# A change to a kernel

A Trainium2 kernel in raw Bass. Each change is traced through the code before it is run; then its result is given, and at the end why.

## The inputs

From the reference program:

~~~python
kernel_name = 'mk_adj_resnorm_d2_adj_r2_3a7ebd'
_drawn_inputs = setup_inputs
def setup_inputs(seed: int=0):
    np.random.seed(seed)
    _w = jnp.asarray
    def _rec_inputs():
        import jax
        import jax.numpy as jnp
        _gk = jax.random.key(seed)
        x = 7.22e-05 + 1 * jax.random.normal(jax.random.fold_in(_gk, 1), (16, 512, 128), jnp.float32)
        _a = jax.random.bernoulli(jax.random.fold_in(_gk, 2), 0.03125, (512, 512))
        _a = jnp.logical_or(_a, jnp.swapaxes(_a, -1, -2))
        _a = jnp.logical_or(_a, jnp.eye(512, dtype=bool))
        _af = _a.astype(jnp.float32)
        _af = _af * jax.random.uniform(jax.random.fold_in(_gk, 3), (512, 512), jnp.float32, 0.05, 0.000976562)
        adj = _af
        return (x, adj)
    x, adj = _rec_inputs()
    def _L0_gnn_setup():
        import jax, jax.numpy as jnp
        import numpy as np
        N_STEPS = 8
        SPATIAL_SCALE = 1.0
        key = jax.random.key(seed)
        ks = jax.random.split(key, 6)
        B, N, D = (32, 512, 128)
        x = jax.random.normal(ks[0], (B, N, D), dtype=jnp.float32)
        adj_mx = jax.random.uniform(ks[1], (N, N), dtype=jnp.float32) / N
        alpha_train = jnp.ones((N,), dtype=jnp.float32)
        w = jnp.eye(D, dtype=jnp.float32) + 0.01 * jax.random.normal(ks[2], (D, D), dtype=jnp.float32)
        d = jax.random.uniform(ks[3], (D,), dtype=jnp.float32)
        fc_in_w = jax.random.normal(ks[4], (D, D), dtype=jnp.float32) * (1.0 / np.sqrt(D))
        fc_in_b = jnp.zeros((D,), dtype=jnp.float32)
        return {'x': x, 'adj_mx': adj_mx, 'alpha_train': alpha_train, 'w': w, 'd': d, 'fc_in_w': fc_in_w, 'fc_in_b': fc_in_b, 'vt': 0}
    _L0_gnn_all = _L0_gnn_setup()
    _L0_gnn_in = {k: v for k, v in _L0_gnn_all.items() if k in ('alpha_train', 'w', 'd', 'fc_in_w', 'fc_in_b')}
    del _L0_gnn_all
    def _L1_gnn_setup():
        import jax, jax.numpy as jnp
        import numpy as np
        B, N, IN_DIM, OUT_DIM, H = (2, 2048, 128, 128, 4)
        HEAD_DIM = OUT_DIM // H
        EDGE_P = 0.01
        key = jax.random.key(seed)
        k1, k2, k3 = jax.random.split(key, 3)
        h = jax.random.normal(k1, (B, N, IN_DIM), dtype=jnp.float32)
        W = jax.random.normal(k2, (IN_DIM, 3 * OUT_DIM), dtype=jnp.float32) / np.sqrt(IN_DIM)
        adj = (jax.random.uniform(k3, (N, N)) < EDGE_P).astype(jnp.float32)
        adj = jnp.maximum(adj, jnp.eye(N, dtype=jnp.float32))
        return {'h': h, 'W': W, 'adj': adj}
    _L1_gnn_all = _L1_gnn_setup()
    _L1_gnn_in = {k: v for k, v in _L1_gnn_all.items() if k in ('W',)}
    del _L1_gnn_all
    return {'x': x, 'adj': adj, 'L0_gnn_alpha_train': _L0_gnn_in['alpha_train'], 'L0_gnn_w': _L0_gnn_in['w'], 'L0_gnn_d': _L0_gnn_in['d'], 'L0_gnn_fc_in_w': _L0_gnn_in['fc_in_w'], 'L0_gnn_fc_in_b': _L0_gnn_in['fc_in_b'], 'L1_gnn_W': _L1_gnn_in['W']}
def setup_inputs(seed=0):
    import zlib
    import numpy as np
    out = dict(_drawn_inputs(seed))
    spreads = {'L0_gnn_alpha_train': (1.0, 0.2), 'L0_gnn_fc_in_b': (0.0, 0.1)}
    factors = {}
    for name, (base, spread) in spreads.items():
        noise = np.random.default_rng([zlib.crc32(name.encode()), seed]).standard_normal(out[name].shape)
        drawn = base * np.exp(spread * noise) if base else spread * noise
        out[name] = jnp.asarray(drawn.astype(out[name].dtype))
    for name, factor in factors.items():
        out[name] = (out[name] * factor).astype(out[name].dtype)
    return out
~~~

## The kernel

This version passes the check below. Parts that the changes do not touch are left out, as marked.

~~~python
from contextlib import ExitStack
import concourse.bass as bass
from concourse import mybir
F32 = mybir.dt.float32
F32R = mybir.dt.float32r
ALU = mybir.AluOpType
ACT = mybir.ActivationFunctionType
# ... lines 8 to 18 stand in the diff
HD = D // H
SCALE = HD ** -0.5
EPS = 1e-5
NEG = -1e30
SLOT = D + 2
RS = STEPS + 1
PW = 3
# ... lines 26 to 57 stand in the diff
    ("PV", 0, 0), ("PV", 1, 0), ("PV", 2, 0), ("PV", 3, 0), ("OT", 0, 0),
    ("TR", 0, 0), ("TR", 0, 1), ("TR", 0, 2), ("TR", 0, 3),
    ("S", 2, 0), ("S", 2, 1), ("LN1B", 0, 0), ("S", 2, 2), ("S", 2, 3), ("CB", 0, 0),
    ("X1T", 0, 0),
    ("TR", 1, 0), ("TR", 1, 1), ("TR", 1, 2), ("TR", 1, 3),
    ("Q", 1, 0), ("S", 3, 0), ("S", 3, 1), ("S", 3, 2), ("QL", 1, 0), ("S", 3, 3), ("K", 2, 0),
    ("LN2A", 0, 0), ("KL", 2, 0),
    ("TR", 2, 0), ("TR", 2, 1), ("TR", 2, 2), ("TR", 2, 3), ("LN2B", 0, 0),
    ("TR", 3, 0), ("TR", 3, 1), ("TR", 3, 2), ("TR", 3, 3), ("V", 3, 0),
    ("S0", 0, 0), ("S0", 0, 1), ("S0", 0, 2), ("S0", 0, 3),
# ... lines 68 to 77 stand in the diff
END_KINDS = ("PV", "OT", "CB", "LN2A", "LN2B")
MPB = 4
def events(j, horner, prep, att, end):
    late = att and not horner
    for kind, n, i in LATE_EVENTS if late else EVENTS:
# ... lines 83 to 106 stand in the diff
    with ExitStack() as ctx:
        def sb(name, shape, dt=F32):
            return ctx.enter_context(nc.sbuf_tensor(name, shape, dt))
        def sem(name):
            return ctx.enter_context(nc.semaphore(name))
        ident = sb("ident", [P, P])
# ... lines 113 to 119 stand in the diff
        dcol = sb("dcol", [P, 1])
        dclip = sb("dclip", [P, 1])
# ... lines 122 to 133 stand in the diff
        qh = sb("qh", [P, N], F32R)
        ql = sb("ql", [P, N], F32R)
        kh = sb("kh", [P, N], F32R)
        kl = sb("kl", [P, N], F32R)
        Qs = sb("Qs", [P, H, N], F32R)
        Ks = sb("Ks", [P, H, N], F32R)
        sel = Ks[:, 0:PW, 0:P]
        spread = Ks[:, PW, 0:D]
        V = sb("V", [P, 2, NT, D])
# ... lines 143 to 148 left out
        ET = sb("ET", [P, H, NT, N])
# ... lines 150 to 153 left out
        y = sb("y", [P, NT, D])
        stats = sb("stats", [P, 2, NT, 6])
        mv = sb("mv", [P, 2, NT, 2])
# ... lines 157 to 166 stand in the diff
        psS = [bank("psS0"), bank("psS1")]
        psE = [bank("psE0"), bank("psE1")]
        psO = bank("psO")
        psM = bank("psM")
        R_BANKS = [psL[0], psL[1], psO]
        P_BANKS = psS + psE
# ... lines 173 to 188 left out
        p_hi = sem("p_hi")
        p_lo = sem("p_lo")
        pt_mm = sem("pt_mm")
# ... lines 192 to 203 stand in the diff
        x_high = sem("x_high")
        x_split = sem("x_split")
        x1_done = sem("x1_done")
# ... lines 207 to 228 left out
        def f(ap):
            return ap.bitcast(F32)
        def e_bank(horner, i):
# ... lines 232 to 239 stand in the diff
        out_v = out.rearrange("b (t p) d -> p b t d", p=P)
        block = ctx.enter_context(nc.Block())
        @block.sync
        def _(sp):
            sp.dma_start(w_sb[:, :], w).then_inc(in_w, 16)
            sp.dma_start(dcol[:, :], d.rearrange("(p a) -> p a", a=1)).then_inc(in_w, 16)
            sp.dma_start(alph[:, :], alpha.rearrange("(t p) -> p t", p=P),
                         allow_slow_non_contiguous=True).then_inc(in_alpha, 16)
            for t in range(NT):
                sp.dma_start(adj_sb[:, t, :], adj[t * P:(t + 1) * P, :]).then_inc(in_adj[t], 16)
# ... lines 250 to 262 stand in the diff
                                 y[:, :, :].rearrange("p (o t) d -> p o t d", o=1)).then_inc(y_out, 16)
                def stack(dst, parts, h):
                    rows = slice(h * HD, (h + 1) * HD)
                    for r, part in enumerate(parts):
                        sp.dma_start(f(dst[r * HD:(r + 1) * HD, h, :]),
                                     f(part[rows, :])).then_inc(stacked[h], 16)
                if end and (horner or not prep):
                    store()
                if prep:
                    for h in range(H):
                        if attend:
                            sp.wait_ge(s_mm, s_unit(it - ATT, h, NT))
                        if h == 0:
                            sp.wait_ge(m_ev, MPB * (it - PREP) + 2)
                        stack(Qs, (qh, ql, qh), h)
                        if h == 0:
                            sp.wait_ge(m_ev, MPB * (it - PREP) + 3)
                        stack(Ks, (kh, kh, kl), h)
                        if not horner and h == 1:
                            store()
            run_iterations(sp, iteration)
            sp.wait_ge(y_out, 16 * B + Y_FREE)
        @block.gpsimd
        def _(pool):
            nc.gpsimd.memset(ident[:, :], 0.0).then_inc(c_ident, 1)
# ... lines 288 to 290 left out
            nc.gpsimd.memset(Rst[:, 1, 1:RS + 1, :], 0.0).then_inc(c_pool, 1)
            nc.gpsimd.memset(Rst[:, 0, 2:RS + 1, :], 0.0)
            nc.gpsimd.memset(Rst[:, 0, 1, D + 1:SLOT], 0.0).then_inc(c_pool, 1)
            nc.gpsimd.memset(Rst[:, :, 0, :], 0.0).then_inc(c_pool, 1)
# ... lines 295 to 300 left out
            for i in range(PW):
                nc.gpsimd.memset(f(sel[:, i, :]).rearrange("p (h r) -> p h r", r=QUAD)[:, 0:3, i:RS:PW],
                                 1.0).then_inc(c_pool, 1)
            for t in range(NT):
# ... lines 305 to 315 stand in the diff
                                        ALU.pow).then_inc(root[which], 1)
            def iteration(g, j, horner, prep, attend, end):
                it = g * IPG + j
                if prep:
                    inverse_root(0, it - PREP)
                if end:
                    inverse_root(1, it - END)
                if prep:
                    pool.wait_ge(x1_done, it - PREP + 1)
                    if end:
# ... lines 326 to 334 stand in the diff
            act.wait_ge(in_alpha, 16)
            nc.scalar.activation(rate[:, :], alph[:, :], ACT.Tanh, scale=0.5).then_inc(c_act, 1)
            for t in range(NT):
                act.wait_ge(p_sb, t + 1)
                nc.scalar.activation(Ph[:, t, :], P_sb[:, t, :], ACT.Copy).then_inc(p_hi, 1)
            def power_high(i, m):
                act.wait_ge(pt_mm, i * NT + m + 1)
                nc.scalar.activation(PTh[:, i, m, :], P_BANKS[m][:, :], ACT.Copy).then_inc(pt_hi, 1)
# ... lines 343 to 363 stand in the diff
            def high(bank_ap, dst):
                return nc.scalar.activation(dst, bank_ap, ACT.Copy)
            def exponential(a, parity, h, i, fresh):
                s = s_unit(a, h, i)
                act.wait_ge(s_max, s + 1)
                if not fresh:
                    act.wait_ge(t_mm, s_unit(a, h - 1, 0))
                nc.scalar.activation(E[:, h % 2, i, :], Sm[:, i % 2, :], ACT.Exp, scale=-1.0,
                                     bias=negmax[:, h * NT + i:h * NT + i + 1],
                                     accum_out=sums[:, parity, h * NT + i:h * NT + i + 1]).then_inc(s_exp, 1)
            def iteration(g, j, horner, prep, attend, end):
                it = g * IPG + j
# ... lines 376 to 400 stand in the diff
                    elif kind in ("Q", "K"):
                        act.wait_ge(m_mm, MPB * p + n + 1)
                        if kind == "Q":
                            for h in range(H):
                                act.wait_ge(stacked[h], 6 * 16 * p)
                        dst = {"Q": qh, "K": kh}[kind]
                        high(psM[:, :], dst[:, :]).then_inc(m_hi, 1)
                    elif kind == "V":
                        act.wait_ge(m_mm, MPB * p + n + 1)
                        nc.scalar.activation(V[:, j, :, :], psM[:, :].rearrange("p (t d) -> p t d", d=D),
                                             ACT.Copy).then_inc(m_ev, 1)
# ... lines 412 to 415 left out
                    elif kind == "TR" and i % 2 == 0:
                        act.wait_ge(t_mm, s_unit(a, n, i) + 1)
                        nc.scalar.activation(ET[:, n, i, :], e_bank(horner, i)[:, :], ACT.Copy).then_inc(t_ev[0], 1)
                    elif kind == "OT":
                        act.wait_ge(o_mm, e + 1)
                        nc.scalar.activation(oT[:, :], psO[:, :], ACT.Copy).then_inc(o_ev, 1)
            run_iterations(act, iteration)
        @block.tensor
        def _(pe):
            mm = nc.tensor.matmul
            def repeated(ap, times):
                return bass.AP(ap.tensor, ap.offset, [list(ap.ap[0]), [0, times], list(ap.ap[-1])])
            pe.wait_ge(c_ident, 2)
            pe.wait_ge(in_w, 32)
            nc.tensor.transpose(psM[:, 0:D], w_sb[:, :], ident[:, :]).then_inc(c_pe, 1)
            pe.wait_ge(c_vec, 3)
            mm(psM[:, 0:D], wdT[:, :], wT[:, :], start=True, stop=True).then_inc(c_pe, 1)
            def recurrence(t):
                pe.wait_ge(rec_ev, t + 1)
                for c in range(t // 3 + 1):
                    k0, k1 = 3 * c, min(3 * c + 3, t + 1)
                    last = mm(R_BANKS[c][:, 0:(k1 - k0) * SLOT], Qm[:, :],
                              Rst[:, t % 2, 1 + k0:1 + k1, :], start=True, stop=True)
                last.then_inc(rec_mm, 1)
            def power(i, m):
# ... lines 441 to 444 left out
                pe.wait_ge(pt_lo, NT * (i - 1) + m + 1)
                for left, right, ready, count in ((Ph, PTh, None, 0), (Ph, PTl, pt_lo, NT * i),
                                                  (Pl, PTh, p_lo, NT)):
                    if m == 0 and ready is not None:
                        pe.wait_ge(ready, count)
                    for k in range(NT):
                        last = mm(P_BANKS[m][:, :], left[:, k, at], right[:, i - 1, k, :],
                                  start=left is Ph and right is PTh and k == 0, stop=left is Pl and k == NT - 1)
                last.then_inc(pt_mm, 1)
            for t in range(NT):
                pe.wait_ge(p_sb, t + 1)
                for m in range(NT):
                    last = nc.tensor.transpose(P_BANKS[m][:, t * P:(t + 1) * P],
                                               P_sb[:, t, m * P:(m + 1) * P], ident[:, :])
                    if t == NT - 1:
                        last.then_inc(pt_mm, 1)
# ... lines 461 to 471 left out
            for i in range(PW):
                for k in range(NT if i else 1):
                    for part in (PTh, PTl) if i else (spread,):
                        last = mm(psM[0:3 * QUAD, :], sel[:, i, 0:3 * QUAD],
                                  part[:, i - 1, k, :] if i else repeated(part[:, :], N // D),
                                  start=i == 0, stop=i == PW - 1 and k == NT - 1 and part is PTl)
            last.then_inc(bias_mm, 1)
            pe.wait_ge(bias_in, 2)
            for c in range(3):
                for q in range(4 * c, min(4 * c + 4, RS)):
                    last = nc.tensor.transpose(R_BANKS[c][:, (q - 4 * c) * D:(q - 4 * c + 1) * D],
                                               Rst[:, STEPS % 2, 1 + q, 0:D], ident[:, :])
                last.then_inc(rt_mm, 1)
            pe.wait_ge(bias_lo, 1)
            for q in range(BLK):
# ... lines 487 to 533 stand in the diff
                    pe.wait_ge(stacked[h], 6 * 16 * (a + 1))
                if not fresh or i >= 2:
                    pe.wait_ge(s_max, s - 1)
                mm(psS[i % 2][:, :], Qs[0:KS, h, i * P:(i + 1) * P], Ks[0:KS, h, :],
                   start=True, stop=True).then_inc(s_mm, 1)
            def iteration(g, j, horner, prep, attend, end):
                it = g * IPG + j
                a, p, e = it - ATT, it - PREP, it - END
                for kind, n, i in events(j, horner, prep, attend, end):
# ... lines 543 to 568 stand in the diff
                            last = nc.tensor.transpose(psM[:, t * P:(t + 1) * P], x1[:, t, :], ident[:, :])
                        last.then_inc(m_mm, 1)
                    elif kind in ("Q", "K"):
                        cols = slice(0, D) if kind == "Q" else slice(D, 2 * D)
                        mm(psM[:, :], W_sb[:, cols], x1T[:, :], start=True, stop=True).then_inc(m_mm, 1)
                    elif kind == "V":
                        cols = slice(2 * D, 3 * D)
                        for t in range(NT):
                            nodes = slice(t * P, (t + 1) * P)
                            last = mm(psM[:, nodes], x1T[:, nodes], W_sb[:, cols], start=True, stop=True)
                        last.then_inc(m_mm, 1)
# ... lines 580 to 583 left out
                    elif kind == "TR":
                        r = s_unit(a, n, i)
                        if i == 0:
                            pe.wait_ge(s_exp, s_unit(a, n, NT))
                        evacuated = (a * H + n) * (NT // 2) + i // 2
# ... lines 589 to 595 stand in the diff
                            last = nc.tensor.transpose(e_bank(horner, i)[:, t * P:(t + 1) * P],
                                                       E[:, n % 2, t, i * P:(i + 1) * P], ident[:, :])
                        last.then_inc(t_mm, 1)
                    elif kind == "PV":
# ... lines 600 to 604 left out
                        for h in range(H):
                            rows = slice(h * HD, (h + 1) * HD)
                            last = mm(psO[rows, :], V[:, j, n, rows], ET[:, h, n, :],
                                      start=n == 0, stop=n == NT - 1)
                        if n == NT - 1:
                            last.then_inc(o_mm, 1)
                    elif kind == "CB":
                        pe.wait_ge(o_ev, e + 1)
                        for t in range(NT):
                            last = nc.tensor.transpose(psO[:, t * P:(t + 1) * P],
                                                       oT[:, t * P:(t + 1) * P], ident[:, :])
                        last.then_inc(c_mm, 1)
            run_iterations(pe, iteration)
        @block.vector
        def _(dve):
            V_ = nc.vector
            dve.wait_ge(in_w, 32)
            V_.tensor_scalar(dclip[:, :], dcol[:, :], 0.0, 1.0, ALU.max, ALU.min).then_inc(c_vec, 1)
            dve.wait_ge(c_pe, 1)
            dve.wait_ge(c_vec, 1)
            V_.tensor_copy(wT[:, :], psM[:, 0:D]).then_inc(c_vec, 1)
            V_.tensor_scalar(wdT[:, :], psM[:, 0:D], dclip[:, 0:1], None, ALU.mult).then_inc(c_vec, 1)
# ... lines 627 to 630 left out
            V_.tensor_scalar(decay_ident[:, :], ident[:, :], 1.0 - DT, None, ALU.mult).then_inc(c_vec, 1)
# ... lines 632 to 636 left out
            V_.tensor_scalar(nrate[:, :], rate[:, :], -DT / 4, -DT / 4, ALU.mult, ALU.add).then_inc(r_done, 1)
            dve.wait_ge(r_done, 1)
            V_.tensor_scalar(rate[:, :], nrate[:, :], -1.0, None, ALU.mult).then_inc(r_done, 1)
            def recurrence(t):
# ... lines 641 to 648 left out
                V_.tensor_copy(Rst[:, new, 2 + t, :], Rst[:, old, 1 + t, :]).then_inc(rec_ev, 1)
            def power_low(i, m):
                dve.wait_ge(pt_hi, i * NT + m + 1)
                V_.tensor_tensor(PTl[:, i, m, :], P_BANKS[m][:, :], f(PTh[:, i, m, :]),
                                 ALU.subtract).then_inc(pt_lo, 1)
# ... lines 654 to 681 left out
            V_.tensor_tensor(last_r[:, 1, 0:D], last_r[:, 1, 0:D], ident[:, :], ALU.add).then_inc(bias_in, 1)
            dve.wait_ge(bias_hi, 1)
            V_.tensor_tensor(Wst[QUAD:2 * QUAD, :], psM[QUAD:2 * QUAD, :], f(Wst[QUAD:2 * QUAD, :]),
                             ALU.subtract).then_inc(bias_lo, 1)
            dve.wait_ge(bias_hi, 2)
            V_.tensor_tensor(rb[2 * QUAD:3 * QUAD, :, :], psM[2 * QUAD:3 * QUAD, 0:BLK * D].rearrange(
                "p (q d) -> p q d", d=D), f(rb[2 * QUAD:3 * QUAD, :, :]), ALU.subtract).then_inc(bias_lo, 1)
# ... lines 689 to 695 stand in the diff
                return V_.tensor_tensor(dst, bank_ap, f(hi), ALU.subtract)
            def moments(which, count, src):
                s = ln[which]
                for t in range(NT):
                    ins = V_.bn_stats(stats[:, which, t, :], src(t))
                ins.then_inc(s, 1)
                dve.wait_ge(s, 3 * count + 1)
                carry_waits(dve, dve_passed)
                for t in range(NT):
                    ins = V_.bn_aggr(mv[:, which, t, :], stats[:, which, t, :])
                ins.then_inc(s, 1)
                dve.wait_ge(s, 3 * count + 2)
                V_.tensor_scalar(var[:, which, :], mv[:, which, :, 1], EPS, None, ALU.add).then_inc(s, 1)
            def normalise(which, count, src, dst):
                dve.wait_ge(root[which], count + 1)
                for t in range(NT):
                    ins = V_.tensor_scalar(dst(t), src(t), mv[:, which, t, 0:1],
                                           rstd[:, which, t:t + 1], ALU.subtract, ALU.mult)
                return ins
            def maximum(a, h, i, fresh):
# ... lines 716 to 721 left out
                V_.tensor_tensor_reduce(out=Sm[:, i % 2, :], in0=psS[i % 2][:, :], in1=mask[:, i, :],
                                        scale=-SCALE, scalar=3e38, op0=ALU.add, op1=ALU.min,
                                        accum_out=negmax[:, at:at + 1]).then_inc(s_max, 1)
            def iteration(g, j, horner, prep, attend, end):
# ... lines 726 to 743 stand in the diff
                        h_, l_ = {"QL": (qh, ql), "KL": (kh, kl)}[kind]
                        low(psM[:, :], h_[:, :], l_[:, :]).then_inc(m_ev, 1)
                    elif kind == "S":
                        maximum(a, n, i, False)
                    elif kind == "S0":
                        maximum(p, n, i, not attend)
                    elif kind == "TR" and i % 2 == 1:
                        dve.wait_ge(t_mm, s_unit(a, n, i) + 1)
                        V_.tensor_copy(ET[:, n, i, :], e_bank(horner, i)[:, :]).then_inc(t_ev[1], 1)
                    elif kind == "CB":
                        V_.reciprocal(rec[:, :], sums[:, j, :]).then_inc(r_done, 1)
                        dve.wait_ge(c_mm, e + 1)
                        dve.wait_ge(r_done, 6 + e + 1)
                        r_b = bass.AP(rec, 0, [list(rec[:, :].ap[0]), [1, NT], [NT, H], [0, HD]])
                        V_.tensor_tensor(
                            att[:, :, :].rearrange("p t (h d) -> p t h d", h=H),
                            psO[:, :].rearrange("p (t h d) -> p t h d", h=H, d=HD),
                            r_b, ALU.mult).then_inc(c_ev, 1)
                    elif kind == "LN2A":
                        dve.wait_ge(x1_kept, e + 1)
                        dve.wait_ge(c_ev, e + 1 + C_FREE)
                        V_.tensor_tensor(att[:, :, :], att[:, :, :], x1res[:, j, :, :], ALU.add).then_inc(z_done, 1)
                        dve.wait_ge(z_done, e + 1)
                        moments(1, e, lambda t: att[:, t, :])
                    elif kind == "LN2B":
                        dve.wait_ge(y_out, 16 * e + Y_FREE)
                        normalise(1, e, lambda t: att[:, t, :], lambda t: y[:, t, :]).then_inc(y_done, 1)
# ... lines 771 to 787 left out
~~~

## The check

Each version is built for the chip and then run in the instruction-level simulator with its race detector on. The run must end, and the outputs must be finite and agree with the reference within bounds. A version can fail by a data race, a semaphore race, a deadlock, NaN or inf, wrong values, a read of memory that it has not written, or a refusal by the build. The simulator fills memory that was never written with NaN and refuses most reads of bytes that still belong to an earlier tile. The race detector takes semaphore waits and drains, with what follows from them, as order. Queue order serves between TensorE's matmuls and transposes, except in the row-tile case below; on another engine it does not order a compute instruction's write after an earlier compute instruction's read, whatever the distance. It also counts as data races, when nothing orders them, two engines on one PSUM bank and 32-partition quadrant, reads included; two matmuls from different row tiles of one tiling mode into one bank and quadrant; and two Pool instructions in which different Q7 cores both read or both write the same 16 partitions, the cores being counted from each operand's start partition. A wait on an engine's compute instruction covers its earlier compute instructions. Most reads of SBUF or PSUM bytes last written under another tensor's name are refused, padding included.

## Change 1, to the kernel above

~~~diff
--- before.py
+++ after.py
@@ -8,11 +8,8 @@
 B, N, D = 16, 512, 128
 P = 128
 NT = N // P
-GB = 2
-GD = GB * D
-TU = N // GD
-UPS = NT // TU
-NG = B // GB
+IPG = 2
+NG = B // IPG
 STEPS = 8
 DT = 1.0 / STEPS
 H = 4
@@ -26,32 +23,32 @@
 BLK = RS // PW
 QUAD = 32
 KS = 3 * HD
-IPG = GB
-PREP = IPG
-ATT = IPG + 1
-END = IPG + 2
-U_X, U_Z, U_C = 0, GB, PW * GB
-U_B = U_C + UPS
-UPG = U_B + (BLK - 1) * UPS
-EPB = UPG // 2
+PREP, ATT, END = 1, 2, 3
+L0_UNITS = (("XT", 0), ("Z", 1), ("Z", 2), ("C", 2), ("YT", 0), ("J", 0), ("YT", 1), ("J", 1), ("UT", 0))
+L0_BANK = (0, 1, 0, 1, 1, 0, 0, 1, 0)
+L0_SPLIT = (("XT", 0), ("Z", 1), ("Z", 2), ("YT", 0), ("YT", 1))
+UPB = len(L0_UNITS)
+HPB = len(L0_SPLIT)
+EPB = (L0_BANK.count(0), L0_BANK.count(1))
 EVENTS = [
-    ("HORNER", 0, 0), ("PV", 0, 0), ("PV", 1, 0), ("PV", 2, 0), ("PV", 3, 0),
-    ("TR", 0, 0), ("TR", 0, 1), ("S", 1, 0), ("S", 1, 1), ("LN1A", 0, 0),
+    ("HORNER", 0, 0), ("PV", 0, 0), ("PV", 1, 0), ("PV", 2, 0), ("PV", 3, 0), ("LN1A", 0, 0),
     ("HORNER", 1, 0),
-    ("TR", 0, 2), ("TR", 0, 3), ("S", 1, 2), ("S", 1, 3), ("OT", 0, 0), ("LN1B", 0, 0),
+    ("TR", 0, 0), ("TR", 0, 1), ("S", 1, 0), ("S", 1, 1), ("OT", 0, 0),
     ("HORNER", 2, 0),
+    ("TR", 0, 2), ("TR", 0, 3), ("S", 1, 2), ("S", 1, 3), ("LN1B", 0, 0),
+    ("HORNER", 3, 0),
     ("TR", 1, 0), ("TR", 1, 1), ("S", 2, 0), ("S", 2, 1), ("CB", 0, 0),
-    ("HORNER", 3, 0), ("X1T", 0, 0),
+    ("HORNER", 4, 0), ("X1T", 0, 0),
     ("TR", 1, 2), ("TR", 1, 3), ("S", 2, 2), ("S", 2, 3), ("LN2A", 0, 0),
-    ("HORNER", 4, 0), ("Q", 1, 0), ("QL", 1, 0),
+    ("HORNER", 5, 0), ("Q", 1, 0), ("QL", 1, 0),
     ("TR", 2, 0), ("TR", 2, 1), ("S", 3, 0), ("S", 3, 1), ("LN2B", 0, 0),
-    ("HORNER", 5, 0), ("K", 2, 0), ("KL", 2, 0),
-    ("TR", 2, 2), ("TR", 2, 3), ("S", 3, 2), ("S", 3, 3),
-    ("HORNER", 6, 0),
+    ("HORNER", 6, 0), ("K", 2, 0), ("KL", 2, 0),
+    ("HORNER", 7, 0),
+    ("TR", 2, 2), ("TR", 2, 3), ("S", 3, 2), ("S", 3, 3), ("V", 3, 0),
+    ("HORNER", 8, 0),
     ("TR", 3, 0), ("TR", 3, 1), ("S0", 0, 0), ("S0", 0, 1),
-    ("HORNER", 7, 0), ("V", 3, 0),
     ("TR", 3, 2), ("TR", 3, 3), ("S0", 0, 2), ("S0", 0, 3),
-    ("HORNER", 8, 0),
+    ("HORNER", 9, 0),
 ]
 LATE_EVENTS = [
     ("S", 1, 0), ("S", 1, 1), ("LN1A", 0, 0), ("S", 1, 2), ("S", 1, 3),
@@ -68,10 +65,8 @@
     ("S0", 1, 0), ("S0", 1, 1), ("S0", 1, 2), ("S0", 1, 3),
 ]
 HORNER = [
-    [[("XT", 0)], [("XT", 1), ("Z", 0)], [("Z", 1)], [("Z", 2)], [("Z", 3)],
-     [("C", 0)], [("C", 1)], [], [("BC", 0)]],
-    [[], [("BM", 0)], [("BC", 1)], [("BM", 1)], [("BC", 2), ("XS", 0), ("XS", 1)], [("BM", 2)],
-     [("BC", 3)], [], [("BM", 3)]],
+    [("XT", 0), ("Z", 1)], [("Z", 2)], [("C", 2)], [("C", 1)], [("YT", 0)], [("XS", 0), ("J", 0)], [("C", 0)],
+    [("YT", 1)], [("J", 1)], [("UT", 0)],
 ]
 PREP_KINDS = ("LN1A", "LN1B", "X1T", "Q", "QL", "K", "KL", "V", "S0")
 ATT_KINDS = ("TR", "S")
@@ -83,24 +78,23 @@
         if late and kind == "S" and n == 1 and not (prep and j == 0):
             continue
         if kind == "HORNER":
-            for piece, m in HORNER[j][n] if horner else ():
+            for piece, m in HORNER[n] if horner else ():
                 yield piece, m, 0
         elif prep and kind in PREP_KINDS or att and kind in ATT_KINDS or end and kind in END_KINDS:
             yield kind, n, i
 def run_iterations(eng, iteration):
-    for j in range(IPG):
-        iteration(0, j, True, False, False, False)
-    for j in range(IPG):
-        iteration(1, j, True, True, j > 0, False)
+    iteration(0, 0, True, False, False, False)
+    iteration(0, 1, True, True, False, False)
+    iteration(1, 0, True, True, True, False)
+    iteration(1, 1, True, True, True, True)
     with eng.Fori(2, NG - 1) as g:
         for j in range(IPG):
             iteration(g, j, True, True, True, True)
     for j in range(IPG):
         iteration(NG - 1, j, True, True, True, True)
-    for j in range(IPG):
-        iteration(NG, j, False, True, True, True)
-    iteration(NG + 1, 0, False, False, True, True)
-    iteration(NG + 1, 1, False, False, False, True)
+    iteration(NG, 0, False, True, True, True)
+    iteration(NG, 1, False, False, True, True)
+    iteration(NG + 1, 0, False, False, False, True)
 def carry_waits(eng, passed):
     eng.sem_inc(passed, 1)
 def gnn_kernel(nc, x, adj, alpha, w, d, fc_w, fc_b, w_qkv, out):
@@ -113,7 +107,8 @@
         mask = sb("mask", [P, NT, N])
         PTh = sb("PTh", [P, PW, NT, N], F32R)
         PTl = sb("PTl", [P, PW, NT, N], F32R)
-        R = sb("R", [P, RS, D])
+        Rh = sb("Rh", [P, RS, D], F32R)
+        Rl = sb("Rl", [P, RS, D], F32R)
         rb = sb("rb", [P, BLK, D], F32R)
         Wst = sb("Wst", [P, N], F32R)
         W_sb = sb("W_sb", [P, 3 * D])
@@ -122,12 +117,15 @@
         alph = sb("alph", [P, NT])
         rate = sb("rate", [P, NT])
         nrate = sb("nrate", [P, NT])
-        xin = sb("xin", [P, GB, NT, D])
-        zT = sb("zT", [P, PW, GB, N])
-        Yh = sb("Yh", [P, 2, NT, GD], F32R)
-        Yl = sb("Yl", [P, 2, NT, GD], F32R)
-        Xh, Xl = (bass.AP(part, 0, [[2 * NT * GD, P], [NT * D, GB], [D, NT], [1, D]]) for part in (Yh, Yl))
-        u = sb("u", [P, NT, GD])
+        xin = sb("xin", [P, 2, NT, D])
+        z = sb("z", [P, 2, PW, N], F32R)
+        zh, zl = z[:, 0], z[:, 1]
+        Xh = sb("Xh", [P, NT, D], F32R)
+        Xl = sb("Xl", [P, NT, D], F32R)
+        Yh = sb("Yh", [P, NT, D], F32R)
+        Yl = sb("Yl", [P, NT, D], F32R)
+        YT = sb("YT", [P, N])
+        u = sb("u", [P, NT, D])
         x1 = sb("x1", [P, NT, D])
         x1res = sb("x1res", [P, 2, NT, D])
         x1T = sb("x1T", [P, N])
@@ -157,10 +155,11 @@
         var = sb("var", [P, 2, NT])
         rstd = sb("rstd", [P, 2, NT])
         minus_half = sb("minus_half", [P, NT])
-        Rst = bass.AP(zT, 0, [list(zT[:, 0, 0, :].ap[0]), [(RS + 1) * SLOT, 2], [SLOT, RS + 1], [1, SLOT]])
+        Rst = bass.AP(ET, 0, [list(ET[:, 0, 0, :].ap[0]), [(RS + 1) * SLOT, 2], [SLOT, RS + 1], [1, SLOT]])
         P_sb = E[:, 0, :, :]
         adj_sb = E[:, 1, :, :]
-        Ph, Pl = (bass.AP(part, 0, [[2 * NT * GD, P], [N, NT], [1, N]]) for part in (Yh, Yl))
+        Ph = Qs[:, :, :]
+        Pl = bass.AP(z, 0, [list(z[:, 0, 0, :].ap[0]), [N, NT], [1, N]])
         def bank(name):
             return ctx.enter_context(nc.psum_tensor(name, [P, N], F32))
         psL = [bank("psL0"), bank("psL1")]
@@ -192,12 +191,13 @@
         pt_hi = sem("pt_hi")
         pt_lo = sem("pt_lo")
         rt_mm = sem("rt_mm")
-        rt_ev = sem("rt_ev")
+        rt_hi = sem("rt_hi")
+        rt_lo = sem("rt_lo")
         bias_in = sem("bias_in")
         bias_mm = sem("bias_mm")
         bias_hi = sem("bias_hi")
         bias_lo = sem("bias_lo")
-        xin_in = sem("xin_in")
+        xin_in = [sem("xin_in0"), sem("xin_in1")]
         l0_mm = sem("l0_mm")
         l0_hi = sem("l0_hi")
         l0_ev = [sem("l0_ev0"), sem("l0_ev1")]
@@ -232,8 +232,10 @@
             return psE[i % 2] if horner else (psE + psL)[i]
         def is_last(g):
             return isinstance(g, int) and g == NG - 1
-        def units(n):
-            return slice(n * TU, (n + 1) * TU)
+        def l0_unit(it, piece):
+            return UPB * it + L0_UNITS.index(piece)
+        def l0_free(it, bank, count):
+            return EPB[bank] * it + count
         def s_unit(a, h, i):
             return (a * H + h) * NT + i
         x_v = x.rearrange("b (t p) d -> p b t d", p=P)
@@ -250,13 +252,14 @@
             sp.dma_start(Rst[:, 0, 1, 0:D], fc_w).then_inc(in_fc, 16)
             sp.dma_start(Rst[:, 0, 1, D:D + 1], fc_b.rearrange("(p a) -> p a", a=1)).then_inc(in_fc, 16)
             sp.dma_start(W_sb[:, :], w_qkv).then_inc(in_qkv, 16)
-            sp.dma_start(xin[:, :, :, :], x_v[:, 0:GB]).then_inc(xin_in, 16)
+            sp.dma_start(xin[:, 0:1, :, :], x_v[:, 0:1]).then_inc(xin_in[0], 16)
             def iteration(g, j, horner, prep, attend, end):
                 it = g * IPG + j
-                if horner and j == 0 and not is_last(g):
-                    sp.wait_ge(l0_mm, UPG * g + GB)
-                    sp.wait_ge(x_split, (g + 1) * GB)
-                    sp.dma_start(xin[:, :, :, :], x_v[:, bass.ds((g + 1) * GB, GB)]).then_inc(xin_in, 16)
+                if horner and not (is_last(g) and j == 1):
+                    if not isinstance(it, int) or it > 0:
+                        sp.wait_ge(l0_mm, l0_unit(it - 1, ("XT", 0)) + 1)
+                        sp.wait_ge(x_split, it)
+                    sp.dma_start(xin[:, 1 - j:2 - j, :, :], x_v[:, bass.ds(it + 1, 1)]).then_inc(xin_in[1 - j], 16)
                 def store():
                     sp.wait_ge(y_done, it - END + 1)
                     sp.dma_start(out_v[:, bass.ds(it - END, 1)],
@@ -305,11 +308,10 @@
                 pool.wait_ge(p_hi, t + 1)
                 nc.gpsimd.tensor_tensor(Pl[:, t, :], P_sb[:, t, :], f(Ph[:, t, :]),
                                         ALU.subtract).then_inc(p_lo, 1)
-            def low_x(g, b):
-                pool.wait_ge(x_high, g * GB + b + 1)
-                nc.gpsimd.tensor_tensor(Xl[:, b], xin[:, b], f(Xh[:, b]), ALU.subtract).then_inc(x_split, 1)
-            for b in range(GB):
-                low_x(0, b)
+            def low_x(b, parity):
+                pool.wait_ge(x_high, b + 1)
+                nc.gpsimd.tensor_tensor(Xl[:, :, :], xin[:, parity], f(Xh[:, :, :]), ALU.subtract).then_inc(x_split, 1)
+            low_x(0, 0)
             def inverse_root(which, count):
                 pool.wait_ge(ln[which], 3 * count + 3)
                 nc.gpsimd.tensor_tensor(rstd[:, which, :], var[:, which, :], minus_half[:, :],
@@ -326,9 +328,8 @@
                         pool.wait_ge(z_done, it - END + 1)
                     carry_waits(pool, pool_passed)
                     nc.gpsimd.tensor_copy(x1res[:, j, :, :], x1[:, :, :]).then_inc(x1_kept, 1)
-                if horner and j == 1 and not is_last(g):
-                    for b in range(GB):
-                        low_x(g + 1, b)
+                if horner and not (is_last(g) and j == 1):
+                    low_x(it + 1, 1 - j)
             run_iterations(pool, iteration)
         @block.scalar
         def _(act):
@@ -343,21 +344,19 @@
             for i in range(PW - 1):
                 for m in range(NT):
                     power_high(i, m)
-            def split_x(g, b):
-                if b == 0:
-                    act.wait_ge(xin_in, 16 * (g + 1))
-                nc.scalar.activation(Xh[:, b], xin[:, b], ACT.Copy).then_inc(x_high, 1)
+            def split_x(parity, loads):
+                act.wait_ge(xin_in[parity], 16 * loads)
+                nc.scalar.activation(Xh[:, :, :], xin[:, parity], ACT.Copy).then_inc(x_high, 1)
             for m in range(NT):
                 power_high(2, m)
-            for b in range(GB):
-                split_x(0, b)
+            split_x(0, 1)
             act.wait_ge(bias_mm, 1)
             nc.scalar.activation(Wst[0:3 * QUAD, :], psM[0:3 * QUAD, :], ACT.Copy).then_inc(bias_hi, 1)
             for c in range(3):
                 q0, q1 = 4 * c, min(4 * c + 4, RS)
                 act.wait_ge(rt_mm, c + 1)
-                nc.scalar.activation(R[:, q0:q1, :], R_BANKS[c][:, 0:(q1 - q0) * D].rearrange(
-                    "p (q d) -> p q d", d=D), ACT.Copy).then_inc(rt_ev, 1)
+                nc.scalar.activation(Rh[:, q0:q1, :], R_BANKS[c][:, 0:(q1 - q0) * D].rearrange(
+                    "p (q d) -> p q d", d=D), ACT.Copy).then_inc(rt_hi, 1)
             act.wait_ge(bias_mm, 2)
             nc.scalar.activation(rb[0:3 * QUAD, :, :], psM[0:3 * QUAD, 0:BLK * D].rearrange(
                 "p (q d) -> p q d", d=D), ACT.Copy).then_inc(bias_hi, 1)
@@ -376,25 +375,25 @@
                 a, p, e = it - ATT, it - PREP, it - END
                 for kind, n, i in events(j, horner, prep, attend, end):
                     if kind == "XS":
-                        if not is_last(g):
-                            split_x(g + 1, n)
-                    elif kind in ("XT", "Z"):
-                        act.wait_ge(l0_mm, UPG * g + (U_Z if kind == "Z" else U_X) + n + 1)
-                        power = 0 if kind == "XT" else n // GB + 1
-                        nc.scalar.activation(zT[:, power, n % GB, :], psL[n % 2][:, :],
-                                             ACT.Copy).then_inc(l0_ev[n % 2], 1)
-                    elif kind == "C":
-                        act.wait_ge(l0_mm, UPG * g + U_C + n + 1)
-                        high(psL[n % 2][:, :], Yh[:, 0, units(n), :]).then_inc(l0_hi, 1)
-                    elif kind == "BM":
-                        act.wait_ge(l0_mm, UPG * g + U_B + n + 1)
-                        if n < (BLK - 2) * UPS:
-                            high(psL[n % 2][:, :], Yh[:, 1, units(n), :]).then_inc(l0_hi, 1)
+                        if not (is_last(g) and j == 1):
+                            split_x(1 - j, g + j + 1)
+                    elif (kind, n) in L0_SPLIT:
+                        act.wait_ge(l0_mm, l0_unit(it, (kind, n)) + 1)
+                        bank = psL[L0_BANK[L0_UNITS.index((kind, n))]]
+                        if kind == "YT":
+                            high(bank[:, :].rearrange("p (t d) -> p t d", d=D), Yh[:, :, :]).then_inc(l0_hi, 1)
                         else:
-                            if not isinstance(g, int) or g > 0:
-                                act.wait_ge(x1_done, g * GB)
-                            nc.scalar.activation(u[:, units(n % UPS), :], psL[n % 2][:, :],
-                                                 ACT.Copy).then_inc(l0_ev[n % 2], 1)
+                            high(bank[:, :], zh[:, n, :]).then_inc(l0_hi, 1)
+                    elif (kind, n) in L0_UNITS:
+                        act.wait_ge(l0_mm, l0_unit(it, (kind, n)) + 1)
+                        bank = L0_BANK[L0_UNITS.index((kind, n))]
+                        if kind == "UT":
+                            if not isinstance(it, int) or it > 0:
+                                act.wait_ge(x1_done, it)
+                            dst = u[:, :, :].rearrange("p t d -> p (t d)")
+                        else:
+                            dst = YT[:, :]
+                        nc.scalar.activation(dst, psL[bank][:, :], ACT.Copy).then_inc(l0_ev[bank], 1)
                     elif kind == "X1T":
                         act.wait_ge(m_mm, MPB * p + 1)
                         nc.scalar.activation(x1T[:, :], psM[:, :], ACT.Copy).then_inc(m_ev, 1)
@@ -487,47 +486,24 @@
                 last = mm(psM[0:3 * QUAD, q * D:(q + 1) * D], bcols[:, q, :], ident[:, :], start=True, stop=True)
             last.then_inc(bias_mm, 1)
             pe.wait_ge(in_qkv, 16)
-            pe.wait_ge(rt_ev, 3)
-            def next_unit(g, index):
-                if not isinstance(g, int) or g > 0 or index >= 2:
-                    pe.wait_ge(l0_ev[index % 2], EPB * g + index // 2)
-            def coefficients(bank_ap, block, n, alone):
-                for t in range(TU):
-                    nodes = slice((n * TU + t) * P, (n * TU + t + 1) * P)
-                    mm(bank_ap[:, t * GD:(t + 1) * GD], Wst[0:3 * QUAD, nodes],
-                       repeated(rb[0:3 * QUAD, block, :], GB), start=t == 0, stop=False)
-                    for b in range(GB):
-                        for i in range(PW):
-                            last = mm(bank_ap[:, (t * GB + b) * D:(t * GB + b + 1) * D],
-                                      zT[:, i, b, nodes], R[:, block * PW + i, :], start=False,
-                                      stop=alone and t == TU - 1 and b == GB - 1 and i == PW - 1)
+            pe.wait_ge(rt_lo, 3)
+            def coefficients(it, block):
+                bank = psL[1 if block != 1 else 0][:, :]
+                mm(bank, rb[0:3 * QUAD, block, :], Wst[0:3 * QUAD, :], start=True, stop=False)
+                for i in range(PW):
+                    k = block * PW + i
+                    if block == BLK - 1 and i == PW - 1:
+                        pe.wait_ge(l0_ev[0], l0_free(it, 0, 2))
+                    mm(bank, Rh[:, k, :], zh[:, i, :], start=False, stop=False)
+                    mm(bank, Rh[:, k, :], zl[:, i, :], start=False, stop=False)
+                    last = mm(bank, Rl[:, k, :], zh[:, i, :], start=False, stop=block == BLK - 1 and i == PW - 1)
                 return last
-            def powers_of_x(g, n):
-                index, power_, b = U_Z + n, n // GB, n % GB
-                next_unit(g, index)
-                if power_ == 0:
-                    pe.wait_ge(x_split, g * GB + b + 1)
+            def apply_power(bank, high, low, i, fresh):
                 for k in range(NT):
-                    mm(psL[n % 2][:, :], Xh[:, b, k, :], PTh[:, power_, k, :], start=k == 0, stop=False)
-                    mm(psL[n % 2][:, :], Xh[:, b, k, :], PTl[:, power_, k, :], start=False, stop=False)
-                    last = mm(psL[n % 2][:, :], Xl[:, b, k, :], PTh[:, power_, k, :],
-                              start=False, stop=k == NT - 1)
-                last.then_inc(l0_mm, 1)
-            def join(g, n):
-                step, m = n // UPS, n % UPS
-                if isinstance(g, int) and g == 0:
-                    pe.wait_ge(pt_lo, PW * NT)
-                for k in range(NT):
-                    if m == 0 and k == TU:
-                        pe.wait_ge(l0_ev[1], EPB * g + (U_B + n) // 2)
-                    for t in range(TU):
-                        nodes = slice((m * TU + t) * P, (m * TU + t + 1) * P)
-                        out_ap = psL[n % 2][:, t * GD:(t + 1) * GD]
-                        mm(out_ap, PTh[:, PW - 1, k, nodes], Yh[:, step, k, :], start=False, stop=False)
-                        mm(out_ap, PTh[:, PW - 1, k, nodes], Yl[:, step, k, :], start=False, stop=False)
-                        last = mm(out_ap, PTl[:, PW - 1, k, nodes], Yh[:, step, k, :],
-                                  start=False, stop=(k == NT - 1 and t == TU - 1))
-                last.then_inc(l0_mm, 1)
+                    mm(bank[:, :], high[:, k, :], PTh[:, i, k, :], start=fresh and k == 0, stop=False)
+                    mm(bank[:, :], high[:, k, :], PTl[:, i, k, :], start=False, stop=False)
+                    last = mm(bank[:, :], low[:, k, :], PTh[:, i, k, :], start=False, stop=k == NT - 1)
+                return last
             def scores(a, h, i, fresh):
                 s = s_unit(a, h, i)
                 if i == 0:
@@ -543,26 +519,49 @@
                     if kind in ("X1T", "Q", "K", "V"):
                         pe.wait_ge(m_ev, MPB * p + n)
                     if kind == "XT":
-                        if n == 0:
-                            pe.wait_ge(xin_in, 16 * (g + 1))
-                        next_unit(g, U_X + n)
+                        pe.wait_ge(xin_in[j], 16 * (g + 1))
+                        if not isinstance(it, int) or it > 0:
+                            pe.wait_ge(l0_ev[0], l0_free(it, 0, 0))
                         for t in range(NT):
-                            last = nc.tensor.transpose(psL[n % 2][:, t * P:(t + 1) * P],
-                                                       xin[:, n, t, :], ident[:, :])
+                            last = nc.tensor.transpose(psL[0][:, t * P:(t + 1) * P], xin[:, j, t, :], ident[:, :])
                         last.then_inc(l0_mm, 1)
                     elif kind == "Z":
-                        powers_of_x(g, n)
+                        if n == 1:
+                            pe.wait_ge(x_split, it + 1)
+                            if not isinstance(it, int) or it > 0:
+                                pe.wait_ge(l0_ev[1], l0_free(it, 1, 0))
+                        else:
+                            pe.wait_ge(l0_ev[0], l0_free(it, 0, 1))
+                        apply_power(psL[n % 2], Xh, Xl, n - 1, True).then_inc(l0_mm, 1)
+                    elif kind == "C" and n == 2:
+                        pe.wait_ge(l0_ev[1], l0_free(it, 1, 1))
+                        if isinstance(it, int) and it == 0:
+                            pe.wait_ge(bias_lo, 2)
+                        coefficients(it, n).then_inc(l0_mm, 1)
                     elif kind == "C":
-                        next_unit(g, U_C + n)
-                        pe.wait_ge(l0_ev[1], EPB * g + U_C // 2)
-                        if isinstance(g, int) and g == 0:
-                            pe.wait_ge(bias_lo, 2)
-                        coefficients(psL[n % 2][:, :], BLK - 1, n, True).then_inc(l0_mm, 1)
-                    elif kind == "BC":
-                        next_unit(g, U_B + n)
-                        coefficients(psL[n % 2][:, :], BLK - 2 - n // UPS, n % UPS, False)
-                    elif kind == "BM":
-                        join(g, n)
+                        if n == 0:
+                            pe.wait_ge(l0_ev[1], l0_free(it, 1, 3))
+                        coefficients(it, n)
+                    elif kind == "J":
+                        if n == 0:
+                            pe.wait_ge(l0_ev[1], l0_free(it, 1, 3))
+                        else:
+                            pe.wait_ge(l0_ev[0], l0_free(it, 0, 4))
+                        if isinstance(it, int) and it == 0:
+                            pe.wait_ge(pt_lo, PW * NT)
+                        apply_power(psL[n], Yh, Yl, PW - 1, False).then_inc(l0_mm, 1)
+                    elif kind in ("YT", "UT"):
+                        if kind == "UT":
+                            pe.wait_ge(l0_ev[1], l0_free(it, 1, 4))
+                        elif n == 0:
+                            pe.wait_ge(l0_ev[1], l0_free(it, 1, 2))
+                        else:
+                            pe.wait_ge(l0_ev[0], l0_free(it, 0, 3))
+                        bank = psL[L0_BANK[L0_UNITS.index((kind, n))]]
+                        for t in range(NT):
+                            nodes = slice(t * P, (t + 1) * P)
+                            last = nc.tensor.transpose(bank[:, nodes], YT[:, nodes], ident[:, :])
+                        last.then_inc(l0_mm, 1)
                     elif kind == "X1T":
                         pe.wait_ge(x1_done, p + 1)
                         for t in range(NT):
@@ -589,7 +588,7 @@
                         if not horner and not (g == NG and j == 0 and n == 0):
                             pe.wait_ge(t_ev[i % 2], evacuated - 1)
                         elif not horner and i >= 2:
-                            pe.wait_ge(l0_ev[i % 2], EPB * NG)
+                            pe.wait_ge(l0_ev[i % 2], EPB[i % 2] * B)
                         elif not isinstance(evacuated, int) or evacuated > 0:
                             pe.wait_ge(t_ev[i % 2], evacuated)
                         for t in range(NT):
@@ -689,7 +688,11 @@
             dve.wait_ge(c_pool, 9)
             V_.tensor_scalar(mask[:, :, :], adj_sb, 0.0, NEG, ALU.is_equal, ALU.mult).then_inc(c_vec, 1)
             dve.wait_ge(c_vec, 5)
-            dve.wait_ge(rt_ev, 3)
+            for c in range(3):
+                q0, q1 = 4 * c, min(4 * c + 4, RS)
+                dve.wait_ge(rt_hi, c + 1)
+                V_.tensor_tensor(Rl[:, q0:q1, :], R_BANKS[c][:, 0:(q1 - q0) * D].rearrange("p (q d) -> p q d", d=D),
+                                 f(Rh[:, q0:q1, :]), ALU.subtract).then_inc(rt_lo, 1)
             V_.memset(y[:, :, :], 0.0).then_inc(y_out, Y_FREE)
             V_.memset(negmax[:, :], 0.0).then_inc(c_ev, C_FREE)
             def low(bank_ap, hi, dst):
@@ -726,18 +729,20 @@
                 it = g * IPG + j
                 a, p, e = it - ATT, it - PREP, it - END
                 for kind, n, i in events(j, horner, prep, attend, end):
-                    if kind == "C" or kind == "BM" and n < (BLK - 2) * UPS:
-                        number = n if kind == "C" else UPS + n
-                        dve.wait_ge(l0_hi, (BLK - 1) * UPS * g + number + 1)
-                        low(psL[n % 2][:, :], Yh[:, number // UPS, units(n), :],
-                            Yl[:, number // UPS, units(n), :]).then_inc(l0_ev[n % 2], 1)
+                    if (kind, n) in L0_SPLIT:
+                        dve.wait_ge(l0_hi, HPB * it + L0_SPLIT.index((kind, n)) + 1)
+                        bank = L0_BANK[L0_UNITS.index((kind, n))]
+                        if kind == "YT":
+                            low(psL[bank][:, :].rearrange("p (t d) -> p t d", d=D), Yh[:, :, :],
+                                Yl[:, :, :]).then_inc(l0_ev[bank], 1)
+                        else:
+                            low(psL[bank][:, :], zh[:, n, :], zl[:, n, :]).then_inc(l0_ev[bank], 1)
                     elif kind == "LN1A":
-                        for bank_ev in l0_ev:
-                            dve.wait_ge(bank_ev, EPB * g)
-                        moments(0, p, lambda t: u[:, t, j * D:(j + 1) * D])
+                        dve.wait_ge(l0_ev[0], l0_free(p + 1, 0, 0))
+                        moments(0, p, lambda t: u[:, t, :])
                     elif kind == "LN1B":
                         dve.wait_ge(x1_kept, p)
-                        normalise(0, p, lambda t: u[:, t, j * D:(j + 1) * D],
+                        normalise(0, p, lambda t: u[:, t, :],
                                   lambda t: x1[:, t, :]).then_inc(x1_done, 1)
                     elif kind in ("QL", "KL"):
                         dve.wait_ge(m_hi, (MPB - 2) * p + n)
~~~

### Trace

1. Hunks in order.
   - Constants: `NG = B // IPG` is 8, `PREP, ATT, END = 1, 2, 3`; new unit, bank and split tables; `EPB` becomes (5, 4), `UPB` 9, `HPB` 5.
   - `EVENTS`, `HORNER` and `run_iterations` are rewritten.
   - Buffers: `R` becomes `Rh`/`Rl`; `zT` becomes split `z`; `Xh`, `Xl`, `Yh`, `Yl`, `YT` stand alone; `xin` has two single-batch slots; `u` halves. `Rst` moves to `ET`, `Ph` to `Qs`, `Pl` to `z`.
   - Semaphores: `rt_hi`/`rt_lo` replace `rt_ev`; `xin_in` becomes a pair.
   - SP, Pool, ACT, PE and DVE bodies follow the new units.

2. Space. Removed bytes per partition: `R` 4608, `xin` 4096, `zT` 12288, `Yh`+`Yl` 16384, `u` 4096, in all 41472. Added: `Rh`+`Rl` 9216, `xin` 4096, `z` 12288, the four X/Y parts 8192, `YT` 2048, `u` 2048, in all 37888. The total falls.

3. Schedule. it=0 runs horner only; it=1 adds prep (p=0); it=2 adds attend (a=0); it=3 adds end (e=0). it=16 has p=15, a=14, e=13; it=17 has a=15, e=14; it=18 has e=15. All 16 batches pass each stage. In it=17 the skip of `S` head 1 is matched by `("S0", 1, i)` in it=16.

4. Parity of `V[:, j]` and `x1res[:, j]`: written at it=p+1, read at it=e+3, the same parity. Can V be overwritten before PV reads it? Both occur in one iteration, PV first on PE, and ACT writes V after `m_mm` of the later V matmul. For `x1res`, Pool waits `z_done >= it-END+1` before the copy. `sums[:, j]` is read by the reciprocal in CB, before DVE's S0 maximum, whose `s_max` gates the exponential that rewrites it.

5. Bank counts for one batch. Bank 0 events: XT 1, Z2 2, J0 3, YT1 4, UT 5. Bank 1: Z1 1, C2 2, YT0 3, J1 4. PE waits: XT on bank 0 ≥ 5it, Z1 on bank 1 ≥ 4it, Z2 on 5it+1, C2 on 4it+1 and, before its last power, 5it+2; YT0 on 4it+2; J0 and C0 on 4it+3; YT1 on 5it+3; J1 on 5it+4; UT on 4it+4. For it=0 these are 0..4; for it=7, XT waits for 35, Z1 for 28; for it=15, 75 and 60. C1 has no wait of its own; C2's 5it+2 already frees bank 0. UT into bank 0 is covered by J1's wait.

6. Could DVE and ACT increments of one `l0_ev` arrive in either order? Before each unit's matmul PE has waited for the previous count of its bank; ACT waits `l0_unit(it, ...) + 1`, and DVE, in the split units, waits for the `l0_hi` that ACT then raises. The increments therefore form a chain, and no wait can be met by another increment.

7. Does anything disturb C1's partial sum before J0? Between them PE writes `psL[1]` (YT0) and other banks. Between C0 and J1 it writes `psL[0]` (YT1). The Trainium skill's PSUM page says a `first_mm` matmul clears bits only in its own bank, so the accumulation survives: J passes `fresh` False and the block's first matmul covers all 128 × 512.

8. SBUF reuse. `zh[0]` of it is rewritten after XT's `l0_mm`, which follows C0 of it-1 on PE. `YT` is rewritten by J0's copy after YT0's transposes, by J1's after YT1's, and by the next C2's after UT's. `Yh`/`Yl` at YT1 follow J0's reads. `u` at UT waits `x1_done >= it`, that is LN1B of p=it-1; LN1A waits bank 0 ≥ 5(p+1), exactly UT of p.

9. Input slots. it=0 loads x1 into slot 1 with no earlier user. it≥1 waits for XT(it-1) and `x_split >= it`, so slot 1-j's PE, ACT and Pool readers are finished. `split_x(1-j, g+j+1)`: it=0 wants slot 1 load 1; it=1 wants slot 0 load 2; it=14 wants slot 1 load 8, which matches. XT waits `xin_in[j] >= 16*(g+1)`. it=15 loads nothing, and XS and `low_x` are skipped there too.

10. `Xh` is rewritten at XS, after ACT waited for YT0's `l0_mm`, hence after Z1 and Z2, and after the `x_split` that Z1 awaited, so Pool's read of the old `Xh` is finished. `Xl` follows by `x_high >= it+2`.

11. Arithmetic. The coefficient output is now [d, n]: `rb` stationary over 96 rows against `Wst`, and `Rh`/`Rl` against `zh`/`zl`, a transposed form of the old sum with three split products. J forms sum over k of Y[k,d]·PT[k,n], also [d, n]. Transposes by `ident` return it to node-major form, and `u` is flattened as (t d). Operand dtypes pair F32R with F32R; each output is 512 columns, one bank.

12. Setup aliases. `Rst` needs 2·10·130 = 2600 of 8192 elements in `ET`; `Pl` needs 2048 of 3072 in `z`. Later overwrites of `z`, `Qs` and `ET` come after PE setup reads: XT(0), the `m_ev` waits before the first stack, and TR at it=2. Views keep the owning tensor's name. Some setup names (`Qm`, `wT`, `bcols`) are defined in lines left out, so an overlap there cannot be judged.

13. `Rl`: DVE reads `R_BANKS[c]` after `rt_hi >= c+1`, so ACT's read is over; PE waits `rt_lo >= 3` before reusing these banks. Is there a cycle? PE's second `bias_mm` needs only `bias_lo` 1; ACT then gives `bias_hi` 2, DVE `bias_lo` 2, and then `Rl`. PE waits for nothing later, so none forms.

14. Event order for deadlock. TR 0 all precede S 2, TR 1 precede S 3, TR 2 precede S0, satisfying `t_mm >= s_unit(a, h-1, 0)`. X1T, Q, K, V stay in order. Pool's `inverse_root(1)` waits for LN2A, which needs only the older `x1_kept`. SP's load heads its iteration, before the stores and stacks that wait on later events; XS therefore finds its data. In it=16, TR 0 with i=2,3 waits `EPB[i % 2] * B`, 80 and 64, the final counts.

15. Weighing. No fault was found. The riskiest new access is the reuse of `Yh`/`Yl` and of the two banks inside one batch, closed by `pe.wait_ge(l0_ev[0], l0_free(it, 0, 4))` and its companions. The residual risk is an alias in unprinted lines. The forecast is a pass.

Verdict before the run: it passes the check (chance of passing: 84 in 100).

### Result

The version passed the check. It also gave the right result on a Trainium2 chip.

## Why change 1 passed

A near version failed with a semaphore race:

~~~text
SemaphoreRace: Activation (I-612) waits for semaphore $131 xin_in >= 16, which can be met by SP (I-62) (incremented it to 16) and also by SP (I-63) (incremented it to 32): on hardware the wait may pass after either.
~~~

From that version to this one:

~~~diff
--- before.py
+++ after.py
@@ -198,5 +198,5 @@
         bias_hi = sem("bias_hi")
         bias_lo = sem("bias_lo")
-        xin_in = sem("xin_in")
+        xin_in = [sem("xin_in0"), sem("xin_in1")]
         l0_mm = sem("l0_mm")
         l0_hi = sem("l0_hi")
@@ -253,5 +253,5 @@
             sp.dma_start(Rst[:, 0, 1, D:D + 1], fc_b.rearrange("(p a) -> p a", a=1)).then_inc(in_fc, 16)
             sp.dma_start(W_sb[:, :], w_qkv).then_inc(in_qkv, 16)
-            sp.dma_start(xin[:, 0:1, :, :], x_v[:, 0:1]).then_inc(xin_in, 16)
+            sp.dma_start(xin[:, 0:1, :, :], x_v[:, 0:1]).then_inc(xin_in[0], 16)
             def iteration(g, j, horner, prep, attend, end):
                 it = g * IPG + j
@@ -260,5 +260,5 @@
                         sp.wait_ge(l0_mm, l0_unit(it - 1, ("XT", 0)) + 1)
                         sp.wait_ge(x_split, it)
-                    sp.dma_start(xin[:, 1 - j:2 - j, :, :], x_v[:, bass.ds(it + 1, 1)]).then_inc(xin_in, 16)
+                    sp.dma_start(xin[:, 1 - j:2 - j, :, :], x_v[:, bass.ds(it + 1, 1)]).then_inc(xin_in[1 - j], 16)
                 def store():
                     sp.wait_ge(y_done, it - END + 1)
@@ -345,10 +345,10 @@
                 for m in range(NT):
                     power_high(i, m)
-            def split_x(b, parity):
-                act.wait_ge(xin_in, 16 * (b + 1))
+            def split_x(parity, loads):
+                act.wait_ge(xin_in[parity], 16 * loads)
                 nc.scalar.activation(Xh[:, :, :], xin[:, parity], ACT.Copy).then_inc(x_high, 1)
             for m in range(NT):
                 power_high(2, m)
-            split_x(0, 0)
+            split_x(0, 1)
             act.wait_ge(bias_mm, 1)
             nc.scalar.activation(Wst[0:3 * QUAD, :], psM[0:3 * QUAD, :], ACT.Copy).then_inc(bias_hi, 1)
@@ -377,5 +377,5 @@
                     if kind == "XS":
                         if not (is_last(g) and j == 1):
-                            split_x(it + 1, 1 - j)
+                            split_x(1 - j, g + j + 1)
                     elif (kind, n) in L0_SPLIT:
                         act.wait_ge(l0_mm, l0_unit(it, (kind, n)) + 1)
@@ -520,5 +520,5 @@
                         pe.wait_ge(m_ev, MPB * p + n)
                     if kind == "XT":
-                        pe.wait_ge(xin_in, 16 * (it + 1))
+                        pe.wait_ge(xin_in[j], 16 * (g + 1))
                         if not isinstance(it, int) or it > 0:
                             pe.wait_ge(l0_ev[0], l0_free(it, 0, 0))
~~~

The riskiest place is the input load. Setup loads batch 0 into slot 0 of `xin`. Iteration 0 then skips its waits under `if not isinstance(it, int) or it > 0:` and at once loads batch 1 into slot 1. Both DMAs can be in flight together. The increments go to `xin_in[0]` and `xin_in[1 - j]`, so each semaphore has one outstanding load, and `split_x(0, 1)` waits on slot 0's alone. From iteration 1 on, `sp.wait_ge(l0_mm, l0_unit(it - 1, ("XT", 0)) + 1)` and `sp.wait_ge(x_split, it)` hold the next load of a slot until its previous load has been awaited and consumed.

The near version used a single `xin_in` for both loads. Its message says the Activation wait for 16 can be met by SP (I-62) or SP (I-63). The counts 16 and 32 make these the first two increments of `xin_in`, the setup load and iteration 0's load, which SP issues with no wait between them. The message says that the wait may pass after either, and the Trainium skill's DMA page gives the reason: a transfer's engines finish independently, so two transfers in flight on one semaphore can fill each other's count, and each slot in flight needs its own. On a chip the shared count could let ACT copy a partly landed slot (not run).

The trace in hindsight. The forecast was right. Step 9 decided it: slot 1's first load has no earlier user, later loads wait for `l0_mm` and `x_split`, and the load counts match, recounted as slot 1 load 1 at it=0, slot 0 load 2 at it=1 and slot 1 load 8 at it=14. It did not state that the setup load and iteration 0's load overlap, so that a shared semaphore would race. Step 6 asked that question only of `l0_ev`, and step 15 ranked `Yh`/`Yl` and bank reuse as riskiest, passing over the place where the near version failed. Step 12 left aliases in unprinted lines open; the pass settles that for the checker, and the correct chip result agrees.

To carry over. When a change splits one input load into double-buffered loads, find the loads that can be in flight together and check that each in-flight slot that is awaited alone increments its own semaphore, with wait counts recounted per slot.
